# A change to a kernel

A Trainium2 kernel in raw Bass. Each change is traced through the code before it is run; then its result is given, and at the end why.

## The inputs

The reference program's inputs, by name, type and shape:

~~~text
L0_attn_x: float32 [8, 1024, 256]
L0_attn_Wq: float32 [256, 256]
L0_attn_bq: float32 [256]
L0_attn_Wk: float32 [256, 256]
L0_attn_bk: float32 [256]
L0_attn_Wv: float32 [256, 256]
L0_attn_bv: float32 [256]
L0_attn_Wp: float32 [256, 256]
L0_attn_bp: float32 [256]
L0_attn_rel_bias_table: float32 [32, 16]
L0_ffn_col_emb: float32 [16, 256]
L0_ffn_gate_w1: float32 [256, 128]
L0_ffn_gate_b1: float32 [128]
L0_ffn_gate_w2: float32 [128, 16]
L0_ffn_gate_b2: float32 [16]
L0_ffn_W_cols: float32 [16, 256, 64]
L0_ffn_b_cols: float32 [16, 64]
L0_ffn_proj_w: float32 [1024, 256]
L0_ffn_proj_b: float32 [256]
L0_ffn_ln_g: float32 [256]
L0_ffn_ln_b: float32 [256]
~~~

## The kernel

This version passes the check below. Parts that the changes do not touch are left out, as marked.

~~~python
from contextlib import ExitStack
import numpy as np
import concourse.bass as bass
from concourse import mybir
from concourse.alu_op_type import AluOpType as ALU
F32 = mybir.dt.float32
BF16 = mybir.dt.bfloat16
ACT = mybir.ActivationFunctionType
AX = mybir.AxisListType
P = 128
B, T, C = 8, 1024, 256
H, D = 16, 16
GH = 4
NG = H // GH
NT = T // P
CT = 2
CH = CT * P
NC = T // CH
KC = C // P
E = 16
N = 64
EM = E * N // P
BUCKETS = 32
LOWEST = -3.0e38
OFF = -1.0e30
STACK = 6 * D
Q_PARTS = (0, 0, 0, 1, 1, 2)
K_PARTS = (0, 1, 2, 0, 1, 0)
LEAD = NG + 1
HALF = 512
EXTRA = E
QKV = 3 * C + EXTRA
STEPS = [
# ... lines 34 to 37 left out
NS = len(STEPS)
SLOTS = NS * GH
BIASED = [0, 1, 2, 6, 7, 8, 9]
LAST_STEP = (2, NS - 1)
RING = 3
PROBS = 4
SETUP = 2
ROW_TILES = [
# ... lines 46 to 53 left out
EARLY, LATE = range(3), range(3, len(ROW_TILES))
ALL_ROWS = [(h, k) for ks in (EARLY, LATE) for h in range(GH) for k in ks]
ROW_AT = {row: at for at, row in enumerate(ALL_ROWS)}
FIRST_LATE = (0, LATE[0])
PV_AFTER = 8
SPREAD = 4
SHEAR = 3 * P
N_OFF = 512
CHOSEN_STEPS = 8
NORM_STEPS = 5
M_PIECE = 2
C_PIECES = CT * EM // M_PIECE
N_PIECES = 2
BESIDE = {1: [('columns', 3)],
          2: [('widen', None), ('columns', 4)],
          3: [('center', None)],
          4: [('columns', 5)],
          5: [('columns', 6)],
          6: [('columns', 7)],
          7: [('x_turn', None)],
          9: [('y2_stats', None)],
          8: [('ffn_in', None)],
          10: [('skip', None)],
          11: [('qk_begun', 0), ('qk', 0)],
          12: [('load_q', None), ('v', 0)],
          15: [('finish', None), ('qk_begun', 1)],
          16: [('qk', 1)],
          17: [('hidden', None)],
          19: [('keep_rest', None), ('v', 1)],
          21: [('gate', None), ('o_turn', 0)],
          23: [('qk_turn', 0), ('choose', None)],
          25: [('left', 0), ('tie', None), ('middle', 0)],
          24: [('rest_in', None)],
          26: [('choice', None), ('y_turn', 0)],
          28: [('load_k', None), ('project_begun', 0)],
          29: [('project', 0)],
          30: [('qk_turn', 1)],
          31: [('left', 1), ('mask_turn', None)],
          32: [('y_turn', 1)],
          34: [('middle', 1)],
          35: [('project_begun', 1)],
          37: [('project', 1)]}
OPENING = [("stats", None), ("columns", 0), ("columns", 1), ("columns", 2)]
NEURONS = [("neurons", (k, m)) for k in range(EM // N_PIECES) for m in range(N_PIECES)]
FIRST = ["stats", "center", "x_turn", "qk_begun 0", "qk 0", "qk_begun 1", "qk 1", "v 0", "v 1", "hidden", "gate"]
BETWEEN = ["next center", "choose", "next x_turn", "qk_turn 0", "left 0", "middle 0", "later stats", "tie",
           "next qk_begun 0", "next qk 0", "qk_turn 1", "left 1", "choice", "middle 1", "next qk_begun 1", "next qk 1",
           "mask_turn", "next v 0", "next v 1", "next hidden", "next gate"]
FINAL = [stage for stage in BETWEEN if stage.split()[0] not in ("next", "later")]
CLOSING = [("load", None), ("load_v", None), ("neurons", (0, 0)), ("neurons", (0, 1)), ("pv", NS - 1), ("o_out", 1),
           ("neurons", (1, 0)), ("neurons", (1, 1)), ("neurons", (2, 0)), ("shift", None),
           ("neurons", (2, 1)), ("neurons", (3, 0)), ("neurons", (3, 1)), ("o_turn", 1), ("shift_turn", None)]
FRONT = {"stats", "center", "x_turn", "qk_begun", "qk", "v", "hidden", "gate", "choose", "tie", "choice",
         "qk_turn", "mask_turn", "left", "middle"}
FFN = {"ffn_in", "skip", "rest_in", "neurons"}
FFN_LATER = {"columns", "y2_stats", "finish", "keep_rest"}
BANKED = {"x_turn", "qk", "v", "gate", "qk_turn", "mask_turn", "o_turn", "shift_turn",
          "columns", "y_turn", "project"}
PE_TIME = {"score": 2, "pv": 9, "columns": 9, "neurons": 10, "x_turn": 4, "qk": 9, "v": 9, "qk_begun": 9,
           "project_begun": 9, "hidden": 9, "qk_turn": 4, "mask_turn": 2, "o_turn": 4, "y_turn": 4,
           "project": 9}
DVE_TIME = {"score": 2, "center": 7, "qk": 6, "v": 5, "gate": 1, "choose": 3, "tie": 4, "choice": 3,
            "y2_stats": 10, "mask_turn": 3, "left": 6, "o_turn": 6, "project": 6, "finish": 7, "stats": 10}
def with_rows(plan, first, last, rows):
    spare, most = [], 0
    for at, (stage, arg) in enumerate(plan):
        if first <= at < last:
            dve = 8 if (stage, arg) == ("columns", C_PIECES - 1) else DVE_TIME.get(stage, 0)
            most += PE_TIME.get(stage, 0) - dve + (SPREAD if stage == "score" else 0)
        spare.append(most)
    whole, placed, out = max(spare[first:last]), 0, []
    for at, p in enumerate(plan):
        if at == first:
            out += [("row", row) for row in rows[:2]]
            placed = 2
        if at == last:
            out += [("row", row) for row in rows[placed:]]
            placed = len(rows)
        out.append(p)
        while first <= at < last and placed < len(rows) * spare[at] // whole:
            out.append(("row", rows[placed]))
            placed += 1
    return out
NEEDS = {"qk_begun": "x_turn", "qk": "x_turn", "v": "x_turn", "hidden": "x_turn",
         "project_begun": "y_turn", "project": "y_turn",
         "y_turn": "o_turn", "y2_stats": "columns", "choose": "v"}
class Order:
    def __init__(self):
        self.stages, self.banks, self.rings, self.used = [], 0, 0, {}
    def add(self, stage, g, arg=None):
        needs = self.used.get(NEEDS.get(stage))
        if stage in ("left", "middle"):
            needs = self.used["qk_turn", arg]
        if stage == "gate":
            needs = self.used["hidden"]
        if stage == "pv":
            needs = self.used["score", arg]
        self.stages.append((stage, g, arg, self.banks, self.rings, needs))
        ringed = stage in ("score", "neurons", "hidden")
        self.used[stage] = self.rings if ringed else self.banks
        self.used[stage, arg[0] if stage == "score" else arg] = self.used[stage]
        self.banks += stage in BANKED and not (stage == "columns" and arg < C_PIECES - 1)
        self.rings += ringed and not (stage == "neurons" and arg[1] < N_PIECES - 1)
def iteration(batch):
    o = Order()
    for g in range(NG):
        has_front = batch + (g + LEAD) // NC < B
        has_ffn = batch + (g + 2) // NC < B
        has_later = batch + (g + 1) // NC < B
        has_next = not (batch == B - 1 and g == NG - 1)
        has_load = batch < B - 1 or g + 2 < NG
        plan = list(OPENING)
        for i in range(SLOTS):
            s, h = divmod(i, GH)
            plan.append(("score", (s, h)))
            if i >= PV_AFTER and (i - PV_AFTER) % GH == 0:
                done = (i - PV_AFTER) // GH
                plan.append(("pv", done))
                if done == LAST_STEP[0]:
                    plan.append(("o_out", 0))
            plan += [(stage, arg + 2 * (g == 0) if stage in ("y_turn", "project_begun", "project") else arg)
                     for stage, arg in BESIDE.get(i, [])]
        plan += [("pv", s) for s in range((SLOTS - 1 - PV_AFTER) // GH + 1, NS - 1)]
        plan += CLOSING
        def here(stage):
            return (has_front if stage in FRONT else has_ffn if stage in FFN else has_later if stage in FFN_LATER
                    else has_next if stage in ("widen", "shift", "shift_turn")
                    else has_load if stage in ("load_q", "load_k", "load", "load_v")
                    else (g == NG - 1 or (g == 0 and batch > 0)) if stage in ("y_turn", "project_begun", "project")
                    else True)
        plan = [(stage, arg) for stage, arg in plan if here(stage)]
        if has_next:
            plan = with_rows(plan, 0, plan.index(("shift", None)), ALL_ROWS)
        for stage, arg in plan:
            o.add(stage, g, arg)
    if batch == B - 1:
        for k in range(NC // 2, NC):
            o.add("y_turn", NG - 1, k)
            o.add("project_begun", NG - 1, k)
            o.add("project", NG - 1, k)
    return o
def prologue():
    o = Order()
    def add(stage, g):
        stage, *arg = stage.removeprefix("next ").removeprefix("later ").split()
        o.add(stage, g, int(arg[0]) if arg else None)
    def between(g, beside):
        for stage in BETWEEN:
            at = g + {"next": 1, "later": 2}.get(stage.split()[0], 0)
            if at < 0:
                add(stage, at)
            for stage, at, arg in beside.get(stage, []):
                o.add(stage, at, arg)
    for stage in FIRST:
        add(stage, -LEAD)
        if stage == "x_turn":
            o.add("stats", -4)
    between(-5, {})
    between(-4, {"middle 1": [("load_q", -2, None), ("load_k", -2, None)],
                 "next hidden": [("skip", -2, None)]})
    pieces = [[(stage, -2, arg) for stage, arg in NEURONS[k:k + N_PIECES]] for k in range(0, len(NEURONS), N_PIECES)]
    between(-3, {**dict(zip(("next x_turn", "next qk 0", "next qk 1", "next v 1"), pieces)),
                 "middle 1": [("load_q", -1, None), ("load_k", -1, None)], "next gate": [("rest_in", -2, None)]})
    early = len(EARLY) * GH
    rows = [[("row", -1, row) for row in ALL_ROWS[k:k + 2]] for k in range(0, early, 2)]
    between(-2, {**dict(zip(("choose", "left 0", "middle 0", "next qk 1", "next v 1", "next gate"), rows)),
                 "middle 1": [("load", -2, None), ("load_v", -2, None)]})
    plan = [(stage, int(arg[0]) if arg else None) for stage, *arg in map(str.split, FINAL)]
    plan += [("y2_stats", None), ("ffn_in", None), ("load", None), ("widen", None), ("finish", None)]
    plan += [("skip", None), ("load_v", None), ("keep_rest", None), ("rest_in", None)] + NEURONS
    for stage, arg in [("columns", k) for k in range(C_PIECES)]:
        o.add(stage, -1, arg)
    done = early
    for at, (stage, arg) in enumerate(plan):
        o.add(stage, -1, arg)
        upto = early + (len(ALL_ROWS) - early) * (at + 1) // len(plan)
        for row in ALL_ROWS[done:upto]:
            o.add("row", -1, row)
        done = upto
    o.add("shift", -1)
    o.add("shift_turn", -1)
    return o
def layer_kernel(nc, a, out):
    ctx = ExitStack()
    with ctx:
        def sb(name, shape, dt=F32):
            return ctx.enter_context(nc.sbuf_tensor(name, shape, dt))
        def pb(name, shape, dt=F32):
            return ctx.enter_context(nc.psum_tensor(name, shape, dt))
        def sem(name):
            return ctx.enter_context(nc.semaphore(name))
        kept_d = nc.dram_tensor("kept_d", (B, NC, P, 2, CT * C), F32, kind="Internal").ap()
        parts_d = nc.dram_tensor("parts_d", (B, 3, 2 * KC, P, T), BF16, kind="Internal").ap()
        v_d = nc.dram_tensor("v_d", (B, P, NT, C), F32, kind="Internal").ap()
        rest_d = nc.dram_tensor("rest_d", (B, P, NT, C), F32, kind="Internal").ap()
        offsets_d = nc.dram_tensor("offsets_d", (2, H, N_OFF), F32, kind="Internal").ap()
        sheared_d = nc.dram_tensor("sheared_d", (2, H, P, SHEAR), F32, kind="Internal").ap()
# ... lines 251 to 272 left out
        stats = sb("stats", [P, CT, 6])
# ... lines 274 to 280 left out
        skip = again[:, 0, :].rearrange("p (t f) -> p t f", f=C)
        ffn_t = again[:, 1, :].rearrange("p (k n) -> p k n", n=CH)
        def normed(g):
            return (skip, ffn_t) if g == -LEAD else (xn, xn_t)
        rest = sb("rest", [P, CT, C])
        qk = sb("qk", [P, CT, 2 * C])
        rot = sb("rot", [P, CT, 2 * C])
        parts = [sb(f"part{i}", [P, 2 * KC, CH], BF16) for i in range(3)]
        left = sb("left", [P, 2 * KC, P])
# ... lines 290 to 316 left out
        shift = sb("shift", [P, GH * NT])
# ... lines 318 to 342 left out
        bank_drained = [sem(f"bank_drained{i}") for i in range(2)]
# ... lines 344 to 388 left out
        inv_ready = sem("inv_ready")
        rest_in_done = [sem(f"rest_in{i}") for i in range(2)]
        result_out = [sem(f"result_out{i}") for i in range(2)]
        parts_of_run = [prologue(), iteration(0), iteration(1), iteration(B - 2), iteration(B - 1)]
        LOOPS = B - 3
        assert parts_of_run[2].banks % 2 == 0 and parts_of_run[2].rings % RING == 0
        def run(engine, body):
            banks, rings = 0, 0
            for order, b in zip(parts_of_run, (-1, 0, None, B - 2, B - 1)):
                if b is None:
# ... lines 399 to 402 left out
                    banks += LOOPS * order.banks
                    rings += LOOPS * order.rings
                else:
                    body(order.stages, b, (banks // 2 + SETUP, banks % 2), (rings, rings % RING))
                    banks += order.banks
                    rings += order.rings
        def bank_use(bank_n, use):
            return (use + bank_n[1]) % 2, bank_n[0] + (use + bank_n[1]) // 2
        def projected(b, g):
            return b if g == NG - 1 else b - 1
        def chunk_of(b, g):
            n = g + LEAD
            if g < 0:
                return n // NC, n % NC, n
            fb, c = b + n // NC, n % NC
            return fb, c, fb * NC + c
        def ffn_of(b, g, ahead):
            m = g + ahead
            if g < 0:
                return m // NC, m % NC, m
            fb, c = b + m // NC, m % NC
            return fb, c, fb * NC + c
        def next_group(b, g):
            ab, ag = (0, 0) if g < 0 else (b, g + 1) if g + 1 < NG else (b + 1, 0)
            return ab, ag, ab * NG + ag
        def loaded_group(b, g):
            tb, tg = (0, g + 2) if g < 0 else (b, g + 2) if g + 2 < NG else (b + 1, g + 2 - NG)
            return tb, tg, tb * NG + tg
        def wait(eng, s, value):
            if not isinstance(value, int) or value > 0:
                eng.wait_ge(s, value)
        def alone(eng):
            eng.sem_inc(counted, 1)
        block = ctx.enter_context(nc.Block())
        @block.sync
        def _(sp):
            def every(ap1d, n):
                return bass.AP(ap1d.tensor, 0, [[0, P], [1, n]])
            x_v = a["x"].rearrange("b (c t p) f -> b c p t f", c=NC, p=P)
            out_v = out.rearrange("b (c t p) f -> b c p t f", c=NC, p=P)
            def load_x(fb, c):
                wait(sp, xn_ready, fb * NC + c - 1)
                alone(sp)
                sp.dma_start(x[:, c % 2], x_v[fb, c]).then_inc(x_in[c % 2], 16)
# ... lines 447 to 486 left out
            def load_near():
                sp.wait_ge(sheared, 32)
                for r, near in enumerate((near_cols, near_rows)):
                    sp.dma_start(near[:, :, :], bass.AP(sheared_d.tensor, r * H * P * SHEAR + P - r,
                                                        [[SHEAR - 1, P], [P * SHEAR, H], [1, 2 * P]])) \
                        .then_inc(near_in, 16)
            def load_half(tb, tg, part, of, at, stack, landed):
                lanes = slice((tg % 2) * GH * D, (tg % 2 + 1) * GH * D)
                times = slice(part * HALF, (part + 1) * HALF)
                for r in range(2 * 3):
                    src = parts_d[tb, of[r], at + tg // 2, lanes, times].rearrange("(d h) t -> d h t", d=D)
                    sp.dma_start(stack[tg % 2][r * D:(r + 1) * D, :, times], src).then_inc(landed[tg % 2], 16)
            def body(stages, b, bank_n, ring_n):
                for stage, g, arg, banks, rings, needs in stages:
# ... lines 501 to 538 left out
                    elif stage == "v" and arg == 1:
                        sp.wait_ge(v_ready, n * CT + CT)
                        alone(sp)
                        sp.dma_start(v_d[fb, :, c * CT:(c + 1) * CT, :], v[:, :, :]).then_inc(v_out, 16)
                    elif stage == "x_turn":
                        if g > -LEAD:
                            sp.wait_ge(bank_drained[i], use + 2)
                            alone(sp)
                            sp.dma_start(kept_d[fb, c], kept[:, :, :]).then_inc(kept_out, 16)
                        if not isinstance(n, int) or n + 2 < B * NC:
                            load_x(*((fb, c + 2) if c + 2 < NC else (fb + 1, c + 2 - NC)))
                    elif stage == "middle" and arg == 1:
                        for i, ready in enumerate((hi_ready, mid_ready, lo_ready)):
                            sp.wait_ge(ready, n * CT + CT)
                            alone(sp)
                            sp.dma_start(parts_d[fb, i, :, :, c * CH:(c + 1) * CH].rearrange("q p t -> p q t"),
                                         parts[i][:, :, :]).then_inc(parts_out[i], 16)
                        if g == 1 - LEAD:
                            load_near()
                    elif stage == "ffn_in":
                        mb, mc, m = ffn_of(b, g, 2)
                        sp.wait_ge(kept_out, m * 16)
                        alone(sp)
                        wait(sp, moments2_ready, m)
                        alone(sp)
                        sp.dma_start(again[:, :, :], kept_d[mb, mc]).then_inc(kept_in, 16)
                    elif stage == "rest_in":
                        mb, mc, m = ffn_of(b, g, 2)
                        wait(sp, rest_out, m * 16)
                        alone(sp)
                        sp.dma_start(rest[:, :, :], x_v[mb, mc]).then_inc(x_again, 16)
                    elif stage == "keep_rest":
                        mb, mc, m = ffn_of(b, g, 1)
                        sp.wait_ge(rest_all, m + 1)
                        alone(sp)
                        sp.dma_start(rest_d[mb, :, mc * CT:(mc + 1) * CT, :], rest[:, :, :]).then_inc(rest_out, 16)
                    elif stage == "shift_turn":
                        sp.wait_ge(bank_drained[i], use + 2)
                        for r in range(3):
                            sp.dma_start(stack_q[ag % 2][STACK + r:STACK + r + 1].rearrange("r h (q t) -> r (h q) t", t=P),
                                         shift_t[r * GH * NT:(r + 1) * GH * NT, :]).then_inc(shift_in, 16)
                    elif stage == "y_turn" and arg == 0:
                        sp.wait_ge(rest_out, (b + 1) * (NC * 16))
                        for k in range(2):
                            sp.wait_ge(result_out[k], b * (NC // 2 * 16) + 16)
# ... lines 584 to 586 left out
                    elif stage == "project":
                        pb = projected(b, g)
                        sp.wait_ge(bank_drained[i], use + 2)
                        alone(sp)
                        sp.dma_start(out_v[pb, arg], result[:, arg % 2]).then_inc(result_out[arg % 2], 16)
# ... lines 592 to 606 left out
        def _(pool):
# ... lines 608 to 621 left out
            pool.wait_ge(weights_in, LOADS * 16)
            pool.tensor_tensor(b_rest[:, :], b_rest[:, :], skip[:, 0, :], ALU.add).then_inc(rest_bias, 1)
            pool.wait_ge(rest_bias, 1)
            pool.wait_ge(embedded, 4)
            def body(stages, b, bank_n, ring_n):
                for stage, g, arg, banks, rings, needs in stages:
# ... lines 628 to 667 left out
                    elif stage == "skip":
                        mb, mc, m = ffn_of(b, g, 2)
                        wait(pool, kept_in, m * 16)
                        for t in range(CT):
                            ins = pool.tensor_tensor(skip[:, t, :], skip[:, t, :], b_proj[:, :], ALU.add)
                        ins.then_inc(skip_ready, 1)
                    elif stage == "qk":
                        t = arg
                        q4 = qk[:, t, :].rearrange("p (h s e) -> p h s e", s=2, e=D // 2)
                        q5 = qk[:, t, :].rearrange("p (g h s e) -> p g h s e", h=GH, s=2, e=D // 2)
                        r5 = rot[:, t, :].rearrange("p (g s e h) -> p g h s e", h=GH, s=2, e=D // 2)
                        def turned(k):
                            return rotary[:, c * CT + t, k, :].rearrange("p (g h e) -> p g h e", g=1, h=1) \
                                .to_broadcast((P, 2 * NG, GH, D // 2))
                        pool.wait_ge(bank_drained[i], use + 2)
                        wait(pool, hi_ready, n * CT + (t + 1 - CT))
                        pool.tensor_tensor(r5[:, :, :, 0, :], q5[:, :, :, 1, :], turned(2), ALU.mult)
                        pool.tensor_tensor(r5[:, :, :, 1, :], q5[:, :, :, 0, :], turned(1), ALU.mult) \
                            .then_inc(rope_step, 1)
                        pool.wait_ge(rope_step, n * (2 * CT) + (2 * t + 1))
                        pool.tensor_tensor(q4, q4, rotary[:, c * CT + t, 0, :].rearrange("p (h s e) -> p h s e", h=1, s=1)
                                           .to_broadcast((P, 2 * H, 2, D // 2)), ALU.mult).then_inc(rope_step, 1)
                        pool.wait_ge(rope_step, n * (2 * CT) + (2 * t + 2))
                        r4 = rot[:, t, :].rearrange("p (g d h) -> p g h d", h=GH, d=D)
                        pool.tensor_tensor(r4, qk[:, t, :].rearrange("p (g h d) -> p g h d", h=GH, d=D), r4, ALU.add) \
                            .then_inc(rot_ready, 1)
                    elif stage == "rest_in":
                        mb, mc, m = ffn_of(b, g, 2)
                        pool.wait_ge(x_again, (m + 1) * 16)
                        for t in range(CT):
                            ins = pool.tensor_tensor(rest[:, t, :], rest[:, t, :], b_rest[:, :], ALU.add)
                        ins.then_inc(rest_ready, 1)
                    elif stage == "middle":
                        t = arg
                        pool.wait_ge(mid_ready, n * CT + (t + 1))
                        wait(pool, parts_out[2], n * 16)
                        pool.tensor_tensor(parts[2][:, :, t * P:(t + 1) * P], left[:, :, :],
                                           parts[1][:, :, t * P:(t + 1) * P], ALU.subtract).then_inc(lo_ready, 1)
                    elif stage == "widen":
                        pool.wait_ge(v_in_done, gi * 16 + 16)
                        wait(pool, probs_used, (gi - 1) * NS + PROBS)
                        alone(pool)
                        pool.tensor_copy(v_aug[ag % 2][:, :, :, 0:D],
                                         v_in[:, :, :].rearrange("p t (h d) -> p t h d", d=D)) \
                            .then_inc(v_aug_ready, 1)
                    elif stage == "y2_stats":
                        mb, mc, m = ffn_of(b, g, 1)
                        wait(pool, rstd2_ready, m)
                        pool.wait_ge(moments2_ready, m + 1)
# ... lines 717 to 724 left out
        def _(act):
# ... lines 726 to 744 left out
            act.wait_ge(offsets_out, 16)
            def body(stages, b, bank_n, ring_n):
                for stage, g, arg, banks, rings, needs in stages:
                    fb, c, n = chunk_of(b, g)
# ... lines 749 to 770 left out
                    elif stage == "x_turn":
                        act.wait_ge(bank_filled[i], use + 1)
                        wait(act, kept_out, (n - 1) * 16)
                        for t in range(CT):
                            ins = act.activation(normed(g)[1][:, :, t * P:(t + 1) * P],
                                                 bank[:, t * C:(t + 1) * C].rearrange("p (k n) -> p k n", n=P),
                                                 ACT.Copy)
                        ins.then_inc(bank_drained[i], 1)
                    elif stage == "hidden":
                        act.wait_ge(ring_filled, tile_n + 1)
                        act.activation(hid_t[:, :], ring[(rings + ring_n[1]) % RING][:, 0:CH], ACT.Gelu,
                                       bias=b_hid[:, 0:1]).then_inc(ring_drained, 1)
                    elif stage == "gate":
                        act.wait_ge(bank_drained[i], use + 2)
                        act.activation(gate_th[:, :, :], gate_in[:, :, :], ACT.Tanh, scale=0.5) \
                            .then_inc(tanh_ready, 1)
# ... lines 787 to 796 left out
                    elif stage == "middle":
                        t = arg
                        j, turned = bank_use(bank_n, needs)
                        act.wait_ge(bank_drained[j], turned + 2)
                        wait(act, parts_out[1], n * 16)
                        act.activation(parts[1][:, :, t * P:(t + 1) * P], left[:, :, :], ACT.Copy) \
                            .then_inc(mid_ready, 1)
                    elif stage == "mask_turn":
                        act.wait_ge(bank_filled[i], use + 1)
                        act.activation(others_t[:, c, :], bank[0:E, 0:CH], ACT.Copy).then_inc(bank_drained[i], 1)
                    elif stage == "shift_turn":
                        act.wait_ge(bank_filled[i], use + 1)
                        wait(act, shift_in, gi * 48)
                        act.activation(shift_t[:, :], bank[:, :].bitcast(BF16)[0:3 * GH * NT, 0:P], ACT.Copy) \
                            .then_inc(bank_drained[i], 1)
                    elif stage == "neurons" and arg[1] == N_PIECES - 1:
                        if g == -2 and arg[0] == 0:
# ... lines 814 to 820 left out
                    elif stage == "y_turn":
                        act.wait_ge(bank_filled[i], use + 1)
                        for t in range(CT):
                            ins = act.activation(y_t[:, :, t * P:(t + 1) * P],
                                                 bank[:, t * C:(t + 1) * C].rearrange("p (k n) -> p k n", n=P),
                                                 ACT.Copy)
                        ins.then_inc(bank_drained[i], 1)
            run(act, body)
        @block.tensor
        def _(pe):
            pe.wait_ge(weights_in, LOADS * 16)
            pe.wait_ge(filled, FILLS)
            for r in range(2):
                pe.wait_ge(bank_drained[r], 1)
                pe.matmul(bank_pair[r][0:H, :], y2[0:BUCKETS + 1, 0, 0:H], qk[0:BUCKETS + 1, r, :],
                          start=True, stop=True).then_inc(bank_filled[r], 1)
            pe.wait_ge(bank_drained[0], 2)
            pe.wait_ge(embedded, 4)
            for k in range(KC):
# ... lines 840 to 843 left out
            pe.nop().then_inc(bank_filled[1], 1)
            pe.sem_inc(probs_used, PROBS)
            def body(stages, b, bank_n, ring_n):
                for stage, g, arg, banks, rings, needs in stages:
                    fb, c, n = chunk_of(b, g)
                    i, use = bank_use(bank_n, banks)
                    bank = bank_pair[i]
                    tile_n = ring_n[0] + rings
                    ab, ag, gi = next_group(b, g)
                    G = b * NG + g
                    if stage in BANKED | {"qk_begun", "project_begun"} and not (stage == "columns" and arg > 0):
                        pe.wait_ge(bank_drained[i], use + 1)
                    if NEEDS.get(stage) and stage not in ("y2_stats", "choose"):
                        j, needed = bank_use(bank_n, needs)
                        pe.wait_ge(bank_drained[j], needed + 2)
                    if stage == "score":
                        s, h = arg
                        pe.wait_ge(ring_drained, tile_n + 1)
                        if s == 0 and h == 0:
                            pe.wait_ge(shift_in, G * 48 + 48)
                        half, blocks, _ = STEPS[s]
                        for kb, q0, c0 in blocks:
                            w = (half + 1) * HALF - q0
                            ins = pe.matmul(ring[(rings + ring_n[1]) % RING][:, c0:c0 + w],
                                            stack_k[g % 2][:, h, kb * P:(kb + 1) * P],
                                            stack_q[g % 2][:, h, q0:q0 + w], start=True, stop=True)
                        ins.then_inc(ring_filled, 1)
                    elif stage == "pv":
# ... lines 872 to 875 left out
                        if s in (0, LAST_STEP[0] + 1):
                            pe.wait_ge(o_out, b * (2 * NG) + (2 * g + half + 1))
                        pe.wait_ge(ring_drained, ring_n[0] + (needs + (1 + RING)))
                        for kb, q0, c0 in blocks:
                            w = (half + 1) * HALF - q0
# ... lines 881 to 921 left out
                    elif stage == "gate":
                        pe.wait_ge(ring_drained, ring_n[0] + (needs + (1 + RING)))
                        for t in range(CT):
                            ins = pe.matmul(bank[:, t * E:(t + 1) * E], hid_t[:, t * P:(t + 1) * P],
# ... lines 926 to 990 left out
        def _(dve):
# ... lines 992 to 1002 left out
            def each(col):
                return col.rearrange("p (t o) -> p t o", o=1).to_broadcast((P, CT, E))
            def body(stages, b, bank_n, ring_n):
                for stage, g, arg, banks, rings, needs in stages:
# ... lines 1007 to 1050 left out
                    elif stage == "shift":
# ... lines 1052 to 1055 left out
                        step(1)
                        dve.tensor_copy(shift_p[:, 0, :], shift[:, :]).then_inc(shift_step, 1)
                        step(2)
                        dve.tensor_tensor(shift_l[:, 0, :], shift[:, :], shift_p[:, 0, :], ALU.subtract) \
# ... lines 1060 to 1067 left out
                    elif stage == "o_turn":
# ... lines 1069 to 1074 left out
                        dve.tensor_tensor(dst.rearrange("p i (h d) -> p i h d", d=D), o4[:, :, :, 0:D],
                                          inv[:, :, :].rearrange("p i (h o) -> p i h o", o=1)
                                          .to_broadcast((P, 4, GH, D)), ALU.mult).then_inc(bank_drained[i], 1)
                    elif stage == "stats":
                        dve.wait_ge(x_in[c % 2], (fb * (NC // 2) + (c // 2 + 1)) * 16)
# ... lines 1080 to 1089 left out
                    elif stage == "center":
# ... lines 1091 to 1095 left out
                        ins.then_inc(xn_ready, 1)
                    elif stage == "qk":
                        dve.wait_ge(bank_filled[i], use + 1)
                        wait(dve, rot_ready, n * CT + (arg + 1 - CT))
                        dve.tensor_tensor(qk[:, arg, :], bank[:, :], b_qkv[:, 0:2 * C], ALU.add) \
                            .then_inc(bank_drained[i], 1)
                    elif stage == "v":
                        dve.wait_ge(bank_filled[i], use + 1)
                        wait(dve, v_out, n * 16)
                        dve.tensor_tensor(v[:, arg, :], bank[:, 0:C], b_qkv[:, 2 * C:3 * C], ALU.add) \
                            .then_inc(v_ready, 1)
                        dve.wait_ge(norm_step, n * NORM_STEPS + 5)
                        dve.tensor_scalar(like[:, arg, :], bank[:, C:C + E], norm[:, 4, arg:arg + 1], 0.5,
                                          ALU.mult, ALU.add).then_inc(bank_drained[i], 1)
                    elif stage == "gate":
                        dve.wait_ge(bank_filled[i], use + 1)
                        dve.tensor_tensor(gate_in[:, :, :], bank[:, 0:CT * E].rearrange("p (t e) -> p t e", e=E),
                                          b_gate[:, :].rearrange("p (o e) -> p o e", o=1)
                                          .to_broadcast((P, CT, E)), ALU.add).then_inc(bank_drained[i], 1)
                    elif stage == "choose":
                        step = lambda k: dve.wait_ge(chosen, n * CHOSEN_STEPS + k)
                        dve.wait_ge(tanh_ready, n + 1)
                        j, liked = bank_use(bank_n, needs)
                        dve.wait_ge(bank_drained[j], liked + 2)
                        dve.scalar_tensor_tensor(out=logits[:, :, :], in0=gate_th[:, :, :], scalar=0.5,
                                                 in1=like[:, :, :], op0=ALU.mult, op1=ALU.add).then_inc(chosen, 1)
                        step(1)
                        dve.tensor_reduce(top[:, :], logits[:, :, :], AX.X, ALU.max).then_inc(chosen, 1)
                    elif stage == "tie":
                        step = lambda k: dve.wait_ge(chosen, n * CHOSEN_STEPS + k)
                        step(2)
                        dve.tensor_tensor(tied[:, :, :], logits[:, :, :], each(top[:, :]), ALU.is_equal) \
                            .then_inc(chosen, 1)
                        dve.tensor_tensor(below[:, :, :], logits[:, :, :], each(top[:, :]), ALU.subtract) \
                            .then_inc(chosen, 1)
                        step(3)
                        dve.tensor_tensor(ranked[:, :, :], tied[:, :, :],
                                          rank[:, :].rearrange("p (o e) -> p o e", o=1).to_broadcast((P, CT, E)),
                                          ALU.mult).then_inc(chosen, 1)
                    elif stage == "choice":
                        step = lambda k: dve.wait_ge(chosen, n * CHOSEN_STEPS + k)
                        step(5)
                        dve.tensor_reduce(first[:, :], ranked[:, :, :], AX.X, ALU.max).then_inc(chosen, 1)
                        step(6)
                        dve.tensor_tensor(others[:, :, :], ranked[:, :, :], each(first[:, :]), ALU.not_equal) \
                            .then_inc(chosen, 1)
                    elif stage == "mask_turn":
                        dve.wait_ge(share_ready, n + 1)
                        dve.tensor_reduce(total[:, :], shares[:, :, :], AX.X, ALU.add).then_inc(chosen, 1)
                        dve.wait_ge(chosen, n * CHOSEN_STEPS + 8)
                        dve.reciprocal(weight[:, c, :], total[:, :]).then_inc(weight_ready, 1)
                    elif stage == "left":
# ... lines 1148 to 1151 left out
                        dve.tensor_tensor(left[:, :, :], bank[:, :].rearrange("p (q n) -> p q n", n=P),
                                          parts[0][:, :, arg * P:(arg + 1) * P], ALU.subtract) \
                            .then_inc(bank_drained[i], 1)
                    elif stage == "columns" and arg == C_PIECES - 1:
                        dve.wait_ge(bank_filled[i], use + 1)
# ... lines 1157 to 1159 left out
                        for t in range(CT):
                            ins = dve.scalar_tensor_tensor(out=y2[:, t, :], in0=bank[:, t * C:(t + 1) * C],
                                                           scalar=weight[:, mc, t:t + 1], in1=skip[:, t, :],
                                                           op0=ALU.mult, op1=ALU.add)
                        ins.then_inc(bank_drained[i], 1)
                    elif stage == "y2_stats":
                        i, use = bank_use(bank_n, needs)
                        dve.wait_ge(bank_drained[i], use + 2)
                        for t in range(CT):
                            ins = dve.bn_stats(stats2[:, t, :], y2[:, t, :])
                        ins.then_inc(stats2_done, 1)
                        dve.wait_ge(stats2_done, ffn_of(b, g, 1)[2] + 1)
                        alone(dve)
                        for t in range(CT):
# ... lines 1174 to 1183 left out
                    elif stage == "project":
# ... lines 1185 to 1187 left out
                        dve.tensor_tensor(sum_, bank[:, :], sum_, ALU.add) \
                            .then_inc(bank_drained[i], 1)
            run(dve, body)
LOADS = 21
LATE_LOADS = KC + 3
FILLS = 9
_INS = {
# ... lines 1195 to 1226 left out
def kernel(**inputs):
# ... lines 1228 to 1232 left out
    for name, arr in list(given.items()) + list(shape_constants().items()):
        arrays[f"in_{name}_dram"] = arr
        args[name] = nc.dram_tensor(f"in_{name}_dram", arr.shape, mybir.dt.from_np(arr.dtype),
                                    kind="ExternalInput").ap()
    out = nc.dram_tensor("out_0_dram", (B, T, C), F32, kind="ExternalOutput").ap()
# ... lines 1238 to 1241 left out
~~~

## The check

Each version is built for the chip and then run in the instruction-level simulator with its race detector on. The run must end, and the outputs must be finite and agree with the reference within bounds. A version can fail by a data race, a semaphore race, a deadlock, NaN or inf, wrong values, a read of memory that it has not written, or a refusal by the build. The simulator fills memory that was never written with NaN and refuses most reads of bytes that still belong to an earlier tile.

## Change 1, to the kernel above

~~~diff
--- before.py
+++ after.py
@@ -66,34 +66,32 @@
 N_PIECES = 2
 BESIDE = {1: [('columns', 3)],
           2: [('widen', None), ('columns', 4)],
-          3: [('center', None)],
-          4: [('columns', 5)],
+          3: [('keep_rest', None)],
+          4: [('columns', 5), ('choice', None)],
           5: [('columns', 6)],
           6: [('columns', 7)],
           7: [('x_turn', None)],
-          9: [('y2_stats', None)],
-          8: [('ffn_in', None)],
-          10: [('skip', None)],
+          8: [('mask_turn', None), ('ffn_in', None)],
+          10: [('skip', None), ('rest_in', None)],
           11: [('qk_begun', 0), ('qk', 0)],
           12: [('load_q', None), ('v', 0)],
-          15: [('finish', None), ('qk_begun', 1)],
+          15: [('qk_begun', 1)],
           16: [('qk', 1)],
           17: [('hidden', None)],
-          19: [('keep_rest', None), ('v', 1)],
+          19: [('v', 1)],
           21: [('gate', None), ('o_turn', 0)],
-          23: [('qk_turn', 0), ('choose', None)],
-          25: [('left', 0), ('tie', None), ('middle', 0)],
-          24: [('rest_in', None)],
-          26: [('choice', None), ('y_turn', 0)],
+          23: [('qk_turn', 0)],
+          25: [('left', 0), ('middle', 0)],
+          26: [('y_turn', 0)],
           28: [('load_k', None), ('project_begun', 0)],
           29: [('project', 0)],
           30: [('qk_turn', 1)],
-          31: [('left', 1), ('mask_turn', None)],
+          31: [('left', 1)],
           32: [('y_turn', 1)],
           34: [('middle', 1)],
           35: [('project_begun', 1)],
           37: [('project', 1)]}
-OPENING = [("stats", None), ("columns", 0), ("columns", 1), ("columns", 2)]
+OPENING = [("columns", 0), ("columns", 1), ("columns", 2)]
 NEURONS = [("neurons", (k, m)) for k in range(EM // N_PIECES) for m in range(N_PIECES)]
 FIRST = ["stats", "center", "x_turn", "qk_begun 0", "qk 0", "qk_begun 1", "qk 1", "v 0", "v 1", "hidden", "gate"]
 BETWEEN = ["next center", "choose", "next x_turn", "qk_turn 0", "left 0", "middle 0", "later stats", "tie",
@@ -101,12 +99,14 @@
            "mask_turn", "next v 0", "next v 1", "next hidden", "next gate"]
 FINAL = [stage for stage in BETWEEN if stage.split()[0] not in ("next", "later")]
 CLOSING = [("load", None), ("load_v", None), ("neurons", (0, 0)), ("neurons", (0, 1)), ("pv", NS - 1), ("o_out", 1),
-           ("neurons", (1, 0)), ("neurons", (1, 1)), ("neurons", (2, 0)), ("shift", None),
-           ("neurons", (2, 1)), ("neurons", (3, 0)), ("neurons", (3, 1)), ("o_turn", 1), ("shift_turn", None)]
-FRONT = {"stats", "center", "x_turn", "qk_begun", "qk", "v", "hidden", "gate", "choose", "tie", "choice",
-         "qk_turn", "mask_turn", "left", "middle"}
-FFN = {"ffn_in", "skip", "rest_in", "neurons"}
-FFN_LATER = {"columns", "y2_stats", "finish", "keep_rest"}
+           ("neurons", (1, 0)), ("neurons", (1, 1)), ("neurons", (2, 0)), ("shift", None), ("y2_stats", None),
+           ("stats", None), ("choose", None), ("neurons", (2, 1)), ("neurons", (3, 0)), ("finish", None),
+           ("neurons", (3, 1)), ("tie", None), ("o_turn", 1), ("shift_turn", None), ("center", None)]
+FRONT = {"x_turn", "qk_begun", "qk", "v", "hidden", "gate", "choose", "tie", "qk_turn", "left", "middle"}
+FRONT_AHEAD = {"stats", "center"}
+FRONT_BEHIND = {"choice", "mask_turn"}
+FFN = {"ffn_in", "skip", "neurons"}
+FFN_LATER = {"columns", "y2_stats", "finish", "rest_in"}
 BANKED = {"x_turn", "qk", "v", "gate", "qk_turn", "mask_turn", "o_turn", "shift_turn",
           "columns", "y_turn", "project"}
 PE_TIME = {"score": 2, "pv": 9, "columns": 9, "neurons": 10, "x_turn": 4, "qk": 9, "v": 9, "qk_begun": 9,
@@ -136,7 +136,7 @@
     return out
 NEEDS = {"qk_begun": "x_turn", "qk": "x_turn", "v": "x_turn", "hidden": "x_turn",
          "project_begun": "y_turn", "project": "y_turn",
-         "y_turn": "o_turn", "y2_stats": "columns", "choose": "v"}
+         "y_turn": "o_turn", "y2_stats": "columns"}
 class Order:
     def __init__(self):
         self.stages, self.banks, self.rings, self.used = [], 0, 0, {}
@@ -176,7 +176,9 @@
         plan += [("pv", s) for s in range((SLOTS - 1 - PV_AFTER) // GH + 1, NS - 1)]
         plan += CLOSING
         def here(stage):
-            return (has_front if stage in FRONT else has_ffn if stage in FFN else has_later if stage in FFN_LATER
+            return (has_front if stage in FRONT
+                    else batch + (g + LEAD + 1) // NC < B if stage in FRONT_AHEAD
+                    else batch + (g + LEAD - 1) // NC < B if stage in FRONT_BEHIND else has_ffn if stage in FFN else has_later if stage in FFN_LATER
                     else has_next if stage in ("widen", "shift", "shift_turn")
                     else has_load if stage in ("load_q", "load_k", "load", "load_v")
                     else (g == NG - 1 or (g == 0 and batch > 0)) if stage in ("y_turn", "project_begun", "project")
@@ -185,7 +187,7 @@
         if has_next:
             plan = with_rows(plan, 0, plan.index(("shift", None)), ALL_ROWS)
         for stage, arg in plan:
-            o.add(stage, g, arg)
+            o.add(stage, g + (stage in FRONT_AHEAD) - (stage in FRONT_BEHIND), arg)
     if batch == B - 1:
         for k in range(NC // 2, NC):
             o.add("y_turn", NG - 1, k)
@@ -213,19 +215,19 @@
                  "next hidden": [("skip", -2, None)]})
     pieces = [[(stage, -2, arg) for stage, arg in NEURONS[k:k + N_PIECES]] for k in range(0, len(NEURONS), N_PIECES)]
     between(-3, {**dict(zip(("next x_turn", "next qk 0", "next qk 1", "next v 1"), pieces)),
-                 "middle 1": [("load_q", -1, None), ("load_k", -1, None)], "next gate": [("rest_in", -2, None)]})
+                 "middle 1": [("load_q", -1, None), ("load_k", -1, None)], "next gate": [("rest_in", -1, None)]})
     early = len(EARLY) * GH
     rows = [[("row", -1, row) for row in ALL_ROWS[k:k + 2]] for k in range(0, early, 2)]
     between(-2, {**dict(zip(("choose", "left 0", "middle 0", "next qk 1", "next v 1", "next gate"), rows)),
                  "middle 1": [("load", -2, None), ("load_v", -2, None)]})
-    plan = [(stage, int(arg[0]) if arg else None) for stage, *arg in map(str.split, FINAL)]
+    plan = [(stage, int(arg[0]) if arg else None) for stage, *arg in map(str.split, FINAL) if stage not in FRONT_BEHIND]
     plan += [("y2_stats", None), ("ffn_in", None), ("load", None), ("widen", None), ("finish", None)]
-    plan += [("skip", None), ("load_v", None), ("keep_rest", None), ("rest_in", None)] + NEURONS
+    plan += [("skip", None), ("load_v", None), ("stats", None)] + NEURONS + [("center", None)]
     for stage, arg in [("columns", k) for k in range(C_PIECES)]:
         o.add(stage, -1, arg)
     done = early
     for at, (stage, arg) in enumerate(plan):
-        o.add(stage, -1, arg)
+        o.add(stage, 0 if stage in FRONT_AHEAD else -1, arg)
         upto = early + (len(ALL_ROWS) - early) * (at + 1) // len(plan)
         for row in ALL_ROWS[done:upto]:
             o.add("row", -1, row)
@@ -412,13 +414,13 @@
             return b if g == NG - 1 else b - 1
         def chunk_of(b, g):
             n = g + LEAD
-            if g < 0:
+            if isinstance(b, int) and b < 0:
                 return n // NC, n % NC, n
             fb, c = b + n // NC, n % NC
             return fb, c, fb * NC + c
         def ffn_of(b, g, ahead):
             m = g + ahead
-            if g < 0:
+            if isinstance(b, int) and b < 0:
                 return m // NC, m % NC, m
             fb, c = b + m // NC, m % NC
             return fb, c, fb * NC + c
@@ -563,12 +565,12 @@
                         alone(sp)
                         sp.dma_start(again[:, :, :], kept_d[mb, mc]).then_inc(kept_in, 16)
                     elif stage == "rest_in":
-                        mb, mc, m = ffn_of(b, g, 2)
+                        mb, mc, m = ffn_of(b, g, 1)
                         wait(sp, rest_out, m * 16)
                         alone(sp)
                         sp.dma_start(rest[:, :, :], x_v[mb, mc]).then_inc(x_again, 16)
                     elif stage == "keep_rest":
-                        mb, mc, m = ffn_of(b, g, 1)
+                        mb, mc, m = ffn_of(b, g, 0)
                         sp.wait_ge(rest_all, m + 1)
                         alone(sp)
                         sp.dma_start(rest_d[mb, :, mc * CT:(mc + 1) * CT, :], rest[:, :, :]).then_inc(rest_out, 16)
@@ -692,7 +694,7 @@
                         pool.tensor_tensor(r4, qk[:, t, :].rearrange("p (g h d) -> p g h d", h=GH, d=D), r4, ALU.add) \
                             .then_inc(rot_ready, 1)
                     elif stage == "rest_in":
-                        mb, mc, m = ffn_of(b, g, 2)
+                        mb, mc, m = ffn_of(b, g, 1)
                         pool.wait_ge(x_again, (m + 1) * 16)
                         for t in range(CT):
                             ins = pool.tensor_tensor(rest[:, t, :], rest[:, t, :], b_rest[:, :], ALU.add)
@@ -853,7 +855,7 @@
                     G = b * NG + g
                     if stage in BANKED | {"qk_begun", "project_begun"} and not (stage == "columns" and arg > 0):
                         pe.wait_ge(bank_drained[i], use + 1)
-                    if NEEDS.get(stage) and stage not in ("y2_stats", "choose"):
+                    if NEEDS.get(stage) and stage != "y2_stats":
                         j, needed = bank_use(bank_n, needs)
                         pe.wait_ge(bank_drained[j], needed + 2)
                     if stage == "score":
@@ -1115,8 +1117,6 @@
                     elif stage == "choose":
                         step = lambda k: dve.wait_ge(chosen, n * CHOSEN_STEPS + k)
                         dve.wait_ge(tanh_ready, n + 1)
-                        j, liked = bank_use(bank_n, needs)
-                        dve.wait_ge(bank_drained[j], liked + 2)
                         dve.scalar_tensor_tensor(out=logits[:, :, :], in0=gate_th[:, :, :], scalar=0.5,
                                                  in1=like[:, :, :], op0=ALU.mult, op1=ALU.add).then_inc(chosen, 1)
                         step(1)
~~~

### Trace

1. The hunks, in order.
   - BESIDE: center, y2_stats, finish, choose, tie and rest_in leave their slots. keep_rest goes to slot 3, choice to 4, mask_turn to 8, rest_in to 10. OPENING loses stats.
   - CLOSING gains y2_stats, stats, choose, finish, tie and center. The sets FRONT_AHEAD (stats, center) and FRONT_BEHIND (choice, mask_turn) are new; rest_in joins FFN_LATER; keep_rest belongs to no set.
   - NEEDS loses "choose".
   - `here` gets two bounds, and `iteration` shifts g by +1 or -1.
   - The prologue puts its early rest_in at g=-1 instead of g=-2, drops choice, mask_turn, keep_rest and rest_in from its final plan, and adds stats and center for g=0.
   - `chunk_of` and `ffn_of` test b instead of g.
   - rest_in uses ahead 1 (SP and Pool), keep_rest ahead 0.
   - PE drops its "choose" exception. DVE choose loses its wait on `bank_drained[j]`.

2. Indices. With b=0, choice at g=0 is added with g=-1, so `chunk_of` gives n=4, fb=1, c=0, n=4. The prologue's last front chunk is g=-1, n=4, so they match. center at g=3 is added with g=4: n=9, fb=b+2, c=1. In the prologue b=-1, so stats with g=0 gives n=5. At batch 6, stats and center run for g=0,1 (chunks 30, 31), choose for g=0..2 (29..31), and choice for g=0..3 (28..31). At batch 7 none of them run. `LOOPS` covers batches 1 to 5, where every bound holds as in `iteration(1)`. The indices close.

3. The removed wait in choose. Is `like` still ordered before logits reads it? `v` writes like on DVE, and gate's `tensor_tensor` follows on the same queue and raises `bank_drained`. ACT waits for that with `bank_drained[i], use + 2`, then raises tanh_ready, and choose waits `tanh_ready, n + 1`. The Trainium skill's VectorE page says the drain alone does not make a same-engine read safe, but a semaphore does; here the semaphore comes from a later instruction of a strict FIFO engine. This also serves the prologue, where choose comes soon after gate.

4. The chosen counts. choose gives 1 and 2, tie 3 to 5, choice 6 and 7, mask_turn 8. For chunk n, choose and tie sit in one CLOSING, and choice (slot 4) and mask_turn (slot 8) in the next iteration, before choose n+1. The 8 per chunk stay in order. `weight[:, c, :]`: iteration g's mask_turn writes chunk g+4, slot g%4, while columns in that iteration reads chunk g+1. Different slots.

5. rest. Iteration g: slot 3 keeps chunk g, slot 10 loads chunk g+1 behind `wait(sp, rest_out, m * 16)` with m=g+1, and CLOSING finishes g+1. The prologue loads m=0 and finishes it; iteration 0 keeps it. Batch 7 keeps m=31 at g=3. y_turn 0 at g=3 waits for (b+1)*64, which slot 3 of that same g completes. No count is missing.

6. y2_stats against ffn_in. SP ffn_in has `ffn_of(b, g, 2)` and `wait(sp, moments2_ready, m)`. Pool's y2_stats for its chunk waits `pool.wait_ge(moments2_ready, m + 1)`, so the semaphore rises by one per chunk, with that chunk's moments. So ffn_in for chunk g+2 needs y2_stats of chunk g+1, which is in the same iteration g. Before, they stood at slots 8 and 9, so SP paused only briefly. Now ffn_in is still at slot 8 and y2_stats comes after shift in CLOSING. Does anything between slot 8 and CLOSING need SP to get past this wait?

7. Numbers, batch 0, g=0. The prologue has run y2_stats once, at g=-1, m=0: moments2_ready reaches 1. (Its own ffn_in, m=1, waits for 1 and follows y2_stats in the plan, so the prologue passes.) In iteration 0, ffn_in has m=2 and SP waits for 2. The second increment belongs to y2_stats with m=1, in this g's CLOSING on DVE. SP stops at slot 8.

8. Pool. Slot 10: skip has m=2 and `wait(pool, kept_in, m * 16)`, 32. kept_in is raised by ffn_in's DMA; the prologue's DMA brought 16 (chunk 0 lives in `again` without one). So Pool stops at slot 10 until SP issues the m=2 load. Behind skip on Pool's in-order stream stand qk 0 (slot 11) and qk 1 (slot 16), which write rot and raise rot_ready for n=5.

9. Does DVE reach y2_stats without Pool's qk? DVE's order in iteration 0 includes `left` 0 at slot 25 and `left` 1 at slot 31, both before CLOSING. left reads `bank` of the qk_turn, PE's turn of the rotated chunk in rot, and raises `bank_drained` after subtracting `parts[0]`. PE's qk_turn lines are left out, but it has to take rot of n=5, which only Pool's qk finishes (`rot_ready`). Independently, Pool's printed `middle` also follows skip on Pool's queue: it reads left and raises lo_ready after `mid_ready`. left 1 overwrites the same single `left` buffer, so a correct left 1 has to follow it, again behind skip.

10. The cycle is then: DVE at left 0 needs PE's qk_turn; that needs Pool's qk 0; Pool is at skip on kept_in 32; SP is at ffn_in on moments2_ready 2; DVE raises that only in y2_stats, later in its own queue. Could another increment lift moments2_ready early? The count m+1 for chunk m in Pool's wait leaves no spare, and bn_aggr of chunk 1 needs stats2, which DVE fills only in y2_stats. The cycle does not depend on timing.

11. A second place: at g=3, SP's y_turn 0 also stands behind ffn_in, while DVE's project 0 comes before CLOSING. The lines that load result are left out, and g=0 has stopped already.

12. Weighing. Indices, chosen counts, rest and the dropped wait all hold. The y2_stats move leaves ffn_in and skip early in the iteration, waiting for work that now lies behind left on DVE. It is met in the first group of iteration 0, on every schedule, and no racing access was found ahead of it. The forecast is a deadlock.

Verdict before the run: it deadlocks (chance of passing: 4 in 100).

### Result

The version deadlocked.

~~~text
DeadlockException: Deadlock detected!
simulate(): machine quiescent with 48 timeline(s) still parked — deadlock:
  core 0 I-13531: parked on SemWait { wait: SyncWait { sync_type: semaphore, id: 116, ant_name: Some("ring_filled"), wait_mode: sem_ge_imm, wait_value: Some(39), wait_reg: None }, receive_overhead_ns: 7 }
  core 0 I-2141: parked on SemWait { wait: SyncWait { sync_type: semaphore, id: 129, ant_name: Some("kept_in"), wait_mode: sem_ge_imm, wait_value: Some(32), wait_reg: None }, receive_overhead_ns: 35 }
  core 0 I-281: parked on SemWait { wait: SyncWait { sync_type: semaphore, id: 148, ant_name: Some("moments2_ready"), wait_mode: sem_ge_imm, wait_value: Some(2), wait_reg: None }, receive_overhead_ns: 0 }
  core 0 I-3346: parked on SemWait { wait: SyncWait { sync_type: semaphore, id: 113, ant_name: Some("bank_filled1"), wait_mode: sem_ge_imm, wait_value: Some(30), wait_reg: None }, receive_overhead_ns: 4 }
[cut]
~~~

## Trying a fix

Steps 6 to 10 found it: moments2_ready 2 is SP's ffn_in wait, and kept_in 32 is Pool's skip behind it. ffn_in only needs again free, and the last columns piece is the final reader of skip, so waiting for its bank_drained suffices and y2_stats stays late.

~~~diff
--- before.py
+++ after.py
@@ -137,5 +137,5 @@
 NEEDS = {"qk_begun": "x_turn", "qk": "x_turn", "v": "x_turn", "hidden": "x_turn",
          "project_begun": "y_turn", "project": "y_turn",
-         "y_turn": "o_turn", "y2_stats": "columns"}
+         "y_turn": "o_turn", "y2_stats": "columns", "ffn_in": "columns"}
 class Order:
     def __init__(self):
@@ -562,5 +562,6 @@
                         sp.wait_ge(kept_out, m * 16)
                         alone(sp)
-                        wait(sp, moments2_ready, m)
+                        j, added = bank_use(bank_n, needs)
+                        sp.wait_ge(bank_drained[j], added + 2)
                         alone(sp)
                         sp.dma_start(again[:, :, :], kept_d[mb, mc]).then_inc(kept_in, 16)
@@ -856,5 +857,5 @@
                     if stage in BANKED | {"qk_begun", "project_begun"} and not (stage == "columns" and arg > 0):
                         pe.wait_ge(bank_drained[i], use + 1)
-                    if NEEDS.get(stage) and stage != "y2_stats":
+                    if NEEDS.get(stage) and stage not in ("y2_stats", "ffn_in"):
                         j, needed = bank_use(bank_n, needs)
                         pe.wait_ge(bank_drained[j], needed + 2)
~~~

Columns 7 stands at slot 6, before ffn_in at slot 8, so SP, then Pool's skip and both qk stages, can proceed. PE's neurons precede those columns, so their reads of again are covered too. The bank index comes from the same record that y2_stats uses. The risk is a left-out wait, around finish, center or rest, that relied on the old order and was hidden by the first stop. Chance of passing: 70 in 100.

The patched version passed the check.

The pass, never run on a chip, confirms that ffn_in can do without the moments, and that no further fault stops the check. The patch cures the cycle and gives up no part of the change. That the last columns piece is the final reader of `skip`, and that the neurons' reads of `again` are covered, rest on left-out lines. Putting y2_stats back at slot 9 would also break the cycle, but would give up its late place.

## Why change 1 failed

The rule comes from the code: an increment must not stand, in its own engine's queue, behind work that needs something the waiter does only after that wait. Before the change, y2_stats at slot 9 stood ahead of `left` on DVE, so the wait in ffn_in was always met. A chip would hang too; the Trainium skill's hang-debugging page lists unsatisfiable semaphore waits as a cause (not run).

The trace in hindsight. Steps 6 to 10 decided it, and they hold. Step 10 puts DVE at left 0, where it may already stop at score slot 24. The prologue uses 46 banks and 13 rings, and qk_turn 0 is the tenth bank use of iteration 0. That gives `bank_filled1` 30 for qk_turn 0 and `ring_filled` 39 for score slot 24, which fits PE stopped at qk_turn 0 and supports step 9's reading of the left-out PE lines. Step 9's second path, where left 1 must follow Pool's middle, leaned on left-out left lines and was not needed. Steps 6 and 10 inferred the moments2_ready increment from Pool's `m + 1` wait, since the DVE line is left out. Step 11's second place was not reached by the failing run; in the patched version it is gone as well, because SP's ffn_in no longer waits for the late y2_stats. The trace did not ask what ffn_in's wait protects: the buffer `again`, which the end of columns already frees.

To carry over. When a stage is moved later in a static per-engine schedule, list every wait on the semaphores it raises, and follow each waiter's queue to see whether anything now ahead of the moved stage on its own engine depends on something that comes after that wait. Then ask what each such wait protects: an earlier event may already supply it.
